# A change to a kernel

A Trainium2 kernel in Tile. Each change is traced through the code before it is run; then its result is given, and at the end why.

## The inputs

From the reference program:

~~~python
kernel_name = 'mk_decoder_postln_d2_seqx_r4_9d2732'
~~~

The reference program's inputs, by name, type and shape:

~~~text
x: float32 [4, 512, 256]
ctx_512: float32 [4, 1601, 128]
L0_attn_in_proj_weight: float32 [768, 256]
L0_attn_in_proj_bias: float32 [768]
L0_attn_out_proj_weight: float32 [256, 256]
L0_attn_out_proj_bias: float32 [256]
L0_xattn_Wq: float32 [256, 256]
L0_xattn_bq: float32 [256]
L0_xattn_Wk: float32 [128, 256]
L0_xattn_bk: float32 [256]
L0_xattn_Wv: float32 [128, 256]
L0_xattn_bv: float32 [256]
L0_ffn_w_router: float32 [16, 256]
L0_ffn_gate_up_proj: float32 [16, 256, 1024]
L0_ffn_down_proj: float32 [16, 512, 256]
L0_ffn_w_gate: float32 [512, 256]
L0_ffn_w_up: float32 [512, 256]
L0_ffn_w_down: float32 [256, 512]
L1_attn_wq_w: float32 [256, 256]
L1_attn_wq_b: float32 [256]
L1_attn_wk_w: float32 [256, 256]
L1_attn_wk_b: float32 [256]
L1_attn_wv_w: float32 [256, 256]
L1_attn_wv_b: float32 [256]
L1_attn_wo_w: float32 [256, 256]
L1_attn_wo_b: float32 [256]
L1_xattn_Wq: float32 [256, 256]
L1_xattn_bq: float32 [256]
L1_xattn_Wk: float32 [128, 256]
L1_xattn_bk: float32 [256]
L1_xattn_Wv: float32 [128, 256]
L1_xattn_bv: float32 [256]
L1_xattn_Wo: float32 [256, 256]
L1_xattn_bo: float32 [256]
L1_ffn_Wq: float32 [256, 256]
L1_ffn_routers: float32 [255, 256]
L1_ffn_leaf_keys: float32 [256, 256]
L1_ffn_leaf_values: float32 [256, 256]
L1_ffn_Wout_w: float32 [256, 256]
L1_ffn_Wout_b: float32 [256]
~~~

## The kernel

This version passes the check below. Parts that the changes do not touch are left out, as marked.

~~~python
from contextlib import ExitStack
import concourse.bass as bass
import concourse.tile as tile
from concourse import mybir
from concourse._compat import with_exitstack
F32 = mybir.dt.float32
I32 = mybir.dt.int32
U32 = mybir.dt.uint32
AF = mybir.ActivationFunctionType
ALU = mybir.AluOpType
AX = mybir.AxisListType
PSUM = bass.MemoryType.PSUM
DRAM = bass.MemoryType.DRAM
P = 128
D = 256
# ... lines 16 to 18 left out
NT = 16
# ... lines 20 to 24 left out
NE = 16
F = 512
NS = 31
# ... lines 28 to 31 left out
C_COS, C_SIN, C_IE, C_IT, C_IP = 896, 1408, 1920, 1936, 1968
# ... lines 33 to 39 left out
        self.deps, self.take, self.lanes, self.mode = deps, take, lanes, mode
        self.releases, self.users, self.slot = [], 0, None
        self.start = self.end = self.on = None
class Plan:
# ... lines 44 to 49 left out
    def add(self, eng, cost, prio, fn, deps=(), take=(), free=(), lanes=None, mode="full"):
# ... lines 51 to 54 left out
    def hold(self, name, pr, deps=()):
        before = self.turns.get(name)
        n = self.add("none", 0.0, pr, None, [*deps, *([before] if before else [])], take=[name])
        self.turns[name] = n
        return n
# ... lines 60 to 63 left out
    def turn(self, options, mode, drained, burst, away):
        rows = [o for o in options if o[1].mode == "row"]
        rest = [o for o in options if o[1].mode != "row" and o[3] <= drained + 0.15]
# ... lines 67 to 73 left out
    def run(self, tc):
        left, after, ready, released = {}, {}, {}, {}
# ... lines 76 to 83 left out
        free = {e: 0.0 for e in self.LAT}
        row, last, mode, burst, away = [0.0] * 4, 0.0, None, 0, 0.0
        todo = len(self.nodes)
        with tc.manual_schedule():
            while todo:
                best = None
                for queue in ready.values():
                    queue.sort(key=lambda n: (n.prio, n.i))
                    options = []
                    for n in queue[: self.LOOK]:
                        s = max([d.end + self.LAT[d.on] for d in n.deps], default=0.0)
                        ok = True
                        for p in n.take:
# ... lines 97 to 105 left out
                        if on == "pe":
                            if n.mode != mode or n.lanes is None:
                                s = max(s, max(row) + (0.1 if n.mode != mode else 0.0))
                            else:
                                s = max(s, max(row[x] for x in n.lanes))
# ... lines 111 to 114 left out
                        options.append((s, n, on, r))
                    if not options:
                        continue
                    if options[0][2] == "pe":
                        options = self.turn(options, mode, max(row), burst, away)
# ... lines 120 to 126 left out
                for p in n.take:
# ... lines 128 to 130 left out
                if on == "pe":
                    if n.mode == "row":
# ... lines 133 to 135 left out
                    for x in n.lanes or range(4):
                        row[x] = n.end
# ... lines 138 to 142 left out
                for x in n.releases:
                    released[x] = max(released.get(x, 0.0), n.end + self.LAT[on])
                    x.users -= 1
                    if x.users == 0:
                        for p in x.take:
                            self.pools[p][x.slot] = released[x]
                for m in after.get(n, ()):
                    left[m] -= 1
                    if not left[m]:
                        ready.setdefault(m.eng, []).append(m)
# ... lines 153 to 164 left out
def tile_decoder(ctx: ExitStack, tc: tile.TileContext, a, out):
# ... lines 166 to 169 left out
    dr = ctx.enter_context(tc.tile_pool(name="dr", bufs=1, space=DRAM))
# ... lines 171 to 173 left out
        return pso.tile([P, 512], F32, tag="one", name=name)
    def const(name, shape, src, pool=None):
        t = (pool or cp).tile(shape, F32, tag=name, name=name)
        nc.sync.dma_start(t, src)
# ... lines 178 to 181 left out
    XB = [xp.tile([P, 4, D], F32, tag=f"x{b}", name=f"x{b}") for b in range(NB)]
    X = [XB[i // 4][:, i % 4, :] for i in range(NT)]
    XT = [xp.tile([P, 2, L], F32, tag=f"xT{c}", name=f"xT{c}") for c in range(NB)]
    consts = cp.tile([P, NCONST], F32, tag="consts", name="consts")
    ident = consts[:, C_ID : C_ID + P]
    rows = cp.tile([P, NROW], F32, tag="rows", name="rows")
    cols = cp.tile([P, 24], F32, tag="cols", name="cols")
    ctxT = [cp.tile([P, LC], F32, tag=f"ctxT{b}", name=f"ctxT{b}") for b in range(NB)]
# ... lines 190 to 196 stand in the diff
    def copy(on, dst, src):
        if on == "act":
            nc.scalar.copy(dst, src)
        else:
            nc.vector.tensor_copy(dst, src)
    def layernorm(tiles, ys, transposed=True, store=False):
        n = len(tiles)
# ... lines 204 to 213 left out
        for k, i in enumerate(tiles):
            nc.vector.tensor_scalar(
                X[i], ys[k], mv[:, k, 0:1], rs[:, k : k + 1], ALU.subtract, ALU.mult
            )
            if store:
                nc.sync.dma_start(out[i * P : (i + 1) * P, :], X[i])
# ... lines 220 to 222 left out
        for k, i in enumerate(tiles):
            for c in range(2):
                nc.tensor.transpose(pt[:, c, k, :], X[i][:, c * P : (c + 1) * P], ident)
        for k, i in enumerate(tiles):
            nc.scalar.copy(XT[i // 4][:, :, (i % 4) * P : (i % 4 + 1) * P], pt[:, :, k, :])
    def add_row(tiles, row):
        for i in tiles:
            nc.gpsimd.tensor_tensor(X[i], X[i], row, ALU.add)
    def project_tokens(tiles, lhsT, w, name):
        ys = []
        for k0 in range(0, len(tiles), 2):
# ... lines 234 to 239 left out
            for k in (k0, k0 + 1):
                y = yp.tile([P, D], F32, tag=f"y{k}", name=f"{name}_y{k}")
                nc.vector.tensor_tensor(y, po[:, k - k0, :], X[tiles[k]], ALU.add)
                ys.append(y)
        return ys
    def front():
        plan = Plan()
        N, hold = plan.add, plan.hold
        with tc.tile_pool(name="fr", bufs=1) as fr, tc.tile_pool(name="frp", bufs=1, space=PSUM) as frp:
            def slots(name, n, shape):
                plan.pool(name, n)
                return [fr.tile(shape, F32, tag=f"{name}{i}", name=f"{name}{i}") for i in range(n)]
            plan.pool("one", 8)
            ONE = [frp.tile([P, 512], F32, tag=f"one{i}", name=f"one{i}") for i in range(8)]
            w_in = fr.tile([P, 2, 768], F32, tag="w_in", name="w_in")
            b_in = fr.tile([P, 768], F32, tag="b_in", name="b_in")
            w_out0 = fr.tile([P, 2, D], F32, tag="w_out0", name="w_out0")
            wqT0 = fr.tile([P, 2, D], F32, tag="wqT0", name="wqT0")
# ... lines 258 to 264 stand in the diff
                for s in range(NB):
                    nc.sync.dma_start(XT[s], a["xT"][:, s * L : (s + 1) * L].rearrange("(c p) t -> p c t", p=P))
                nc.sync.dma_start(consts, a["consts"])
                nc.scalar.dma_start(rows, a["rows"].partition_broadcast(P))
                for b in range(NB):
                    nc.scalar.dma_start(XB[b], a["x"][b * L : (b + 1) * L, :].rearrange("(k p) d -> p k d", p=P))
                nc.scalar.dma_start(cols, a["cols"])
                for t, n in ((w_out0, "w_out0"), (wqT0, "wqT0"), (wkT0, "wkT0"), (w_rt, "w_router")):
                    nc.sync.dma_start(t, a[n].rearrange("(c p) n -> p c n", p=P))
                nc.sync.dma_start(wv0, a["L0_xattn_Wv"])
# ... lines 275 to 284 stand in the diff
            CX, CXT = slots("cx", 1, [P, 4, D]), slots("cxT", 1, [P, 2, 4, P])
            Y, ST, MV, SD = (slots(n, 2, sh) for n, sh in (
                ("y", [P, 4, D]), ("st", [P, 4, 6]), ("mv", [P, 4, 2]), ("sd", [P, 4])))
            Q, CQ = slots("q", 2, [P, 4, P]), slots("cq", 2, [P, 4])
            PE_, PT, PC = slots("pe", 7, [P, 512]), slots("pT", 2, [P, NKT, P]), slots("pc", 2, [P, P])
            PM, NM, PS = slots("pm", 3, [P, 4]), slots("nm", 3, [P, 2]), slots("ps", 3, [P, 5])
            plan.pool("tile", 2)
            wm = fr.tile([P, 2, KD], F32, tag="wm", name="wm")
            qb = fr.tile([P, 1], F32, tag="qb", name="qb")
            u = fr.tile([P, 2], F32, tag="u", name="u")
            bqk = fr.tile([P, 1], F32, tag="bqbk", name="bqbk")
            lg = fr.tile([P, 4, NE], F32, tag="lg", name="lg")
            top = fr.tile([P, 4, 8], F32, tag="top", name="top")
            ix = fr.tile([P, 4, 8], U32, tag="ix", name="ix")
            bqs = fr.tile([P, 2, P], F32, tag="bqs", name="bqs")
            def weights(n):
                o = ONE[n.slot]
                for m in range(2):
                    ms = slice(m * P, (m + 1) * P)
                    for c in range(2):
                        mm(o[:, ms], wqT0[:, c, ms], wkT0[:, c, :], c, 2)
                for m in range(2):
                    for c in range(2):
                        mm(o[:, 256 + m : 257 + m], wqT0[:, c, m * P : (m + 1) * P], cols[:, 2 + c : 3 + c], c, 2)
                for c in range(2):
                    mm(o[:, 258:259], wkT0[:, c, :], cols[:, c : c + 1], c, 2)
                for c in range(2):
                    mm(o[:, 259:260], bqs[:, c, :], cols[:, 2 + c : 3 + c], c, 2)
# ... lines 313 to 318 left out
            bc = N("dve", 0.4, 0.5, lambda n: nc.vector.tensor_copy(
                bqs, cols[:, 0:2].unsqueeze(2).to_broadcast([P, 2, P])))
            wp = N("pe", 3.0, 0.5, weights, [bc], take=["one"])
            ready = N("dve", 1.0, 0.5, weights_out, [wp], free=[wp])
            def norm(pos, bt, y, parts, extra):
                st, mv, sd = hold("st", pos), hold("mv", pos), hold("sd", pos)
                stats = []
                for s in range(4):
                    def stat(n, s=s):
                        nc.vector.bn_stats(ST[st.slot][:, s, :], Y[y.slot][:, s, :])
                        nc.vector.bn_aggr(MV[mv.slot][:, s, :], ST[st.slot][:, s, :])
                    stats.append(N("dve", 0.59, pos, stat, [st, mv, *parts[s]]))
                va = N("dve", 0.2, pos, lambda n: nc.vector.tensor_scalar_add(
                    SD[sd.slot], MV[mv.slot][:, :, 1], EPS), [sd, *stats], free=[st])
                sq = N("act", 2.9, pos, lambda n: nc.scalar.activation(SD[sd.slot], SD[sd.slot], AF.Sqrt), [va])
                r = N("dve", 0.2, pos, lambda n: nc.vector.reciprocal(SD[sd.slot], SD[sd.slot]), [sq])
                done = []
                for s in range(4):
                    x = N("dve", 0.41, pos, lambda n, s=s: nc.vector.tensor_scalar(
                        XB[s][:, bt, :], Y[y.slot][:, s, :], MV[mv.slot][:, s, 0:1], SD[sd.slot][:, s : s + 1],
                        ALU.subtract, ALU.mult), [r], free=[y, mv, sd])
                    def turn(n, s=s):
                        for c in range(2):
                            nc.tensor.transpose(ONE[n.slot][:, c * P : (c + 1) * P],
                                                XB[s][:, bt, c * P : (c + 1) * P], ident)
                    t = N("pe", 0.23, pos, turn, [x], take=["one"])
                    done.append(N("act", 0.36, pos, lambda n, s=s, t=t: nc.scalar.copy(
                        XT[s][:, :, bt * P : (bt + 1) * P],
                        ONE[t.slot][:, :256].rearrange("p (c k) -> p c k", c=2)), [t], free=[t]))
                    extra(s, x, t)
                return done
            def attention(bt, pos):
                ts = slice(bt * P, (bt + 1) * P)
                qk, v = hold("qk", pos), hold("v", pos)
                got_qk, got_v = [], []
                for s in range(4):
                    def lin(n, s=s):
                        for c in range(2):
                            mm(ONE[n.slot], XT[s][:, c, ts], w_in[:, c, :512], c, 2)
                    def lin_v(n, s=s):
                        for c in range(2):
                            mm(ONE[n.slot][:, :D], XT[s][:, c, ts], w_in[:, c, 512:], c, 2)
                    p = N("pe", cost_mm(1024), pos + 0.05 * s, lin, [qk], take=["one"])
                    got_qk.append(N("dve", dve(512), pos + 0.05 * s, lambda n, s=s, p=p: nc.vector.tensor_tensor(
                        QK[qk.slot][:, :, s, :], ONE[p.slot].rearrange("p (w n) -> p w n", w=2),
                        b_in[:, :512].rearrange("p (w n) -> p w n", w=2), ALU.add), [p], free=[p]))
                    p = N("pe", cost_mm(512), pos + 0.2 + 0.05 * s, lin_v, [v], take=["one"])
                    got_v.append(N("dve", dve(256), pos + 0.2 + 0.05 * s, lambda n, s=s, p=p: nc.vector.tensor_tensor(
                        V[v.slot][:, s, :], ONE[p.slot][:, :D], b_in[:, 512:], ALU.add), [p], free=[p]))
                sc, mx, su = hold("sc", pos), hold("mx", pos), hold("sum", pos)
                scores = []
                for s in range(4):
                    pr = hold("pr", pos + 0.1 + 0.05 * s)
                    def products(n, s=s, pr=pr):
                        (nc.vector if n.on == "dve" else nc.gpsimd).tensor_tensor(
                            PR[pr.slot], QK[qk.slot][:, 1], QK[qk.slot][:, 0, s, :].unsqueeze(1).to_broadcast([P, 4, D]),
                            ALU.mult)
                    m = N("dve|pool", (1.5, 2.6), pos + 0.2 + 0.05 * s, products, [pr, *got_qk])
                    scores.append(N("dve", 1.21, pos + 0.22 + 0.05 * s, lambda n, s=s, pr=pr: nc.vector.tensor_reduce(
                        SC[sc.slot][:, s].rearrange("p t h -> p (t h)"),
                        PR[pr.slot].rearrange("p t (h d) -> p (t h) d", h=H), AX.X, ALU.add), [sc, m], free=[pr]))
                plan.frees(scores[-1], [qk])
                pm = pos + 0.4
                def shifted(n):
                    t = SC[sc.slot]
                    nc.vector.tensor_reduce(MX[mx.slot], t.rearrange("p s t h -> p s h t"), AX.X, ALU.max)
                    nc.vector.tensor_tensor(t, t, MX[mx.slot].unsqueeze(2).to_broadcast([P, 4, 4, H]), ALU.subtract)
                sh = N("dve", 1.0, pm, shifted, [mx, *scores], free=[mx])
                ex = N("act", 0.42, pm, lambda n: nc.scalar.activation(
                    SC[sc.slot], SC[sc.slot], AF.Exp, scale=HD**-0.5), [sh])
                def scaled(n):
# ... lines 390 to 396 left out
                for s in range(4):
# ... lines 398 to 405 left out
                    def added(n, s=s, w=w):
                        e = nc.vector if n.on == "dve" else nc.gpsimd
                        t = PR[w.slot]
                        e.tensor_tensor(t[:, 0:2], t[:, 0:2], t[:, 2:4], ALU.add)
                        e.tensor_tensor(CX[cx.slot][:, s, :], t[:, 0], t[:, 1], ALU.add)
                    sums.append(N("dve|pool", (1.2, 2.0), pos + 0.52 + 0.05 * s, added, [m, cx], free=[w]))
                turned = []
                for c in range(2):
# ... lines 414 to 417 left out
                    t = N("pe", 0.46, pos + 0.7, turn, [cxT, *sums], take=["one"], free=[cx])
                    turned.append(N("act|dve", (act(512), dve(512)), pos + 0.7, lambda n, c=c, t=t: copy(
                        n.on, CXT[cxT.slot][:, c].rearrange("p s t -> p (s t)"), ONE[t.slot]), [t], free=[t]))
                parts = []
                for h in range(2):
                    def proj(n, h=h):
                        for s in (2 * h, 2 * h + 1):
                            for c in range(2):
                                mm(ONE[n.slot][:, (s % 2) * D : (s % 2 + 1) * D], CXT[cxT.slot][:, c, s, :],
                                   w_out0[:, c, :], c, 2)
                    p = N("pe", cost_mm(1024), pos + 0.75, proj, turned, take=["one"], free=[cxT])
                    for s in (2 * h, 2 * h + 1):
                        parts.append([N("dve", dve(256), pos + 0.75, lambda n, s=s, p=p: nc.vector.tensor_tensor(
                            Y[y.slot][:, s, :], ONE[p.slot][:, (s % 2) * D : (s % 2 + 1) * D], XB[s][:, bt, :],
                            ALU.add), [p, y, *biased[4 * s + bt]], free=[p])])
                def residual(s, x, t):
                    r = N("pool", 0.74, pos + 0.9, lambda n: nc.gpsimd.tensor_tensor(
                        XB[s][:, bt, :], XB[s][:, bt, :], rows[:, R_V0 : R_V0 + D], ALU.add), [t])
                    biased[4 * s + bt] = [r]
                return norm(pos + 0.8, bt, y, parts, residual)
            def cross(bt, pos, xts):
                ts = slice(bt * P, (bt + 1) * P)
                q, cq, y = hold("q", pos), hold("cq", pos), hold("y", pos)
                def proj(n):
                    for s in range(4):
                        for c in range(2):
                            mm(ONE[n.slot][:, s * P : (s + 1) * P], wm[:, c, :], XT[s][:, c, ts], c, 2)
                def proj_c(n):
                    for s in range(4):
                        for c in range(2):
                            mm(ONE[n.slot][:, s : s + 1], XT[s][:, c, ts], u[:, c : c + 1], c, 2)
                p = N("pe", 1.8, pos, proj, [q, ready, *xts], take=["one"])
                qs = N("act", act(512) + 0.09, pos, lambda n, p=p: nc.scalar.activation(
                    Q[q.slot].rearrange("p s t -> p (s t)"), ONE[p.slot], AF.Identity, bias=qb[:, 0:1]), [p], free=[p])
                p = N("pe", 1.6, pos + 0.01, proj_c, [cq, ready, *xts], take=["one"])
                cs = N("dve", 0.2, pos + 0.01, lambda n, p=p: nc.vector.tensor_scalar_add(
                    CQ[cq.slot], ONE[p.slot][:, :4], bqk[:, 0:1]), [p], free=[p])
                parts = []
                for s in range(4):
                    ps = pos + 0.05 + 0.22 * s
                    tok, pm, nm, sm_ = (hold(n, ps) for n in ("tile", "pm", "nm", "ps"))
                    banks, maxes = [], []
                    for i, k0 in enumerate(range(0, LC, 512)):
                        k1 = min(k0 + 512, LC)
                        b = N("pe", cost_mm(k1 - k0) + 0.05, ps, lambda n, s=s, k0=k0, k1=k1: mm(
                            ONE[n.slot][:, : k1 - k0], Q[q.slot][:, s, :], ctxT[s][:, k0:k1]), [tok, qs], take=["one"])
                        banks.append(b)
                        maxes.append(N("dve", dve(k1 - k0), ps, lambda n, b=b, i=i, pm=pm, k0=k0, k1=k1: nc.vector.tensor_reduce(
                            PM[pm.slot][:, i : i + 1], ONE[b.slot][:, : k1 - k0], AX.X, ALU.max), [b, pm]))
                    plan.frees(banks[-1], [q])
                    def shift(n, s=s, pm=pm, nm=nm):
                        c, t = CQ[cq.slot][:, s : s + 1], NM[nm.slot]
                        nc.vector.tensor_reduce(t[:, 0:1], PM[pm.slot], AX.X, ALU.max)
                        nc.vector.tensor_tensor(t[:, 0:1], t[:, 0:1], c, ALU.add)
# ... lines 472 to 474 left out
                    for i, k0 in enumerate(range(0, LC, 512)):
                        k1 = min(k0 + 512, LC)
                        w = hold("pe", ps)
# ... lines 478 to 481 left out
                        exps.append((w, e))
                    def inverse(n, sm_=sm_):
                        t = PS[sm_.slot]
                        nc.vector.tensor_reduce(t[:, 4:5], t[:, 0:4], AX.X, ALU.add)
                        nc.vector.reciprocal(t[:, 4:5], t[:, 4:5])
                    inv = N("dve", 0.36, ps + 0.1, inverse, [e for _, e in exps])
                    pT = hold("pT", ps)
                    turned = []
                    for i in range(4):
# ... lines 491 to 496 left out
                        t = N("pe", 0.115 * len(tt), ps + 0.05, turn, [exps[i][1], pT], take=["one"], free=[exps[i][0]])
                        turned.append(N("act|dve", (act(P * len(tt)), dve(P * len(tt))), ps + 0.05,
# ... lines 499 to 502 left out
                    pc = hold("pc", ps)
                    def weigh(n, s=s, pT=pT):
                        for t in range(NKT):
                            kn = kt_size(t)
                            mm(ONE[n.slot][:, :P], ctxN[s][:kn, t, :], PT[pT.slot][:kn, t, :], t, NKT)
                    wt = N("pe", 0.225 * NKT + 0.1, ps + 0.1, weigh, [pc, *turned], take=["one"], free=[pT, tok])
                    co = N("act|dve", (act(P), dve(P)), ps + 0.1, lambda n, pc=pc, wt=wt: copy(
                        n.on, PC[pc.slot], ONE[wt.slot][:, :P]), [wt], free=[wt])
                    po = N("pe", cost_mm(D), ps + 0.1, lambda n, pc=pc: mm(ONE[n.slot][:, :D], PC[pc.slot], wv0),
                           [co], take=["one"], free=[pc])
# ... lines 513 to 519 stand in the diff
                            mm(ONE[n.slot][:, s * NE : (s + 1) * NE], XT[s][:, c, ts], w_rt[:, c, :], c, 2)
                p = N("pe", 0.9, pos + 1.1, logits, xts, take=["one"])
                def first(n):
                    nc.vector.tensor_copy(lg, ONE[p.slot][:, : 4 * NE].rearrange("p (i e) -> p i e", e=NE))
                    for k in range(4):
                        nc.vector.max(top[:, k, :], lg[:, k, :])
                    for k in range(4):
                        nc.vector.max_index(ix[:, k, :], top[:, k, :], lg[:, k, :])
                    nc.vector.tensor_copy(best[:, 0, bt::NB], top[:, :, 0])
                    nc.vector.tensor_copy(best[:, 1, bt::NB], ix[:, :, 0])
                N("dve", 1.7, pos + 1.1, first, [p], free=[p])
            biased = {}
            for bt in range(4):
                for s in range(4):
                    biased[4 * s + bt] = [N("pool", 0.74, bt - 0.5, lambda n, s=s, bt=bt: nc.gpsimd.tensor_tensor(
                        XB[s][:, bt, :], XB[s][:, bt, :], rows[:, R_OUT0 : R_OUT0 + D], ALU.add))]
            for bt in range(4):
                xts = attention(bt, float(bt))
                cross(bt, bt + 1.0, xts)
# ... lines 539 to 541 left out
    def late(name, src):
        k, n = src.shape
        c = k // P
        t = cp1.tile([P, c, n] if c > 1 else [P, n], F32, tag=name, name=name)
        return t, src.rearrange("(c p) n -> p c n", p=P) if c > 1 else src
# ... lines 547 to 551 left out
    def experts():
        plan = Plan()
        N, hold = plan.add, plan.hold
        with tc.tile_pool(name="mi", bufs=1) as mi, tc.tile_pool(name="mip", bufs=1, space=PSUM) as mip:
            def slots(name, n, shape):
                plan.pool(name, n)
                return [mi.tile(shape, F32, tag=f"{name}_{i}", name=f"{name}_{i}") for i in range(n)]
            def et(name, shape, dt=F32):
                return mi.tile(shape, dt, tag=name, name=name)
# ... lines 561 to 571 stand in the diff
            iota_e = consts[:, C_IE : C_IE + NE]
            iota_t = consts[:, C_IT : C_IT + NS]
            iota_p = consts[:, C_IP : C_IP + 1]
            bvs = et("bvs", [P, 2, 2, P])
            score, oh = et("score", [P, NT]), et("oh", [P, NT, NE])
# ... lines 577 to 582 stand in the diff
                nc.vector.tensor_tensor(
                    oh, iota_e.unsqueeze(1).to_broadcast([P, NT, NE]), best[:, 1].unsqueeze(2).to_broadcast([P, NT, NE]),
                    ALU.is_equal)
            mo = N("pool", 0.2, 0.0, lambda n: nc.gpsimd.memset(ones, 1.0))
            o_ = N("dve", 0.6, 0.0, one_hot)
            def counts(n):
                for w, m in enumerate((tri, ones)):
                    mm(ONE[n.slot][:, w * 256 : (w + 1) * 256], m, oh)
            pc = N("pe", 0.9, 0.0, counts, [o_, mo], take=["one"])
            def places(n):
                nc.vector.tensor_copy(rc, ONE[pc.slot].rearrange("p (w i e) -> p w i e", w=2, e=NE))
                nc.vector.memset(base[:, 0, :], 0.0)
                for i in range(NT):
                    nc.vector.tensor_tensor(base[:, i + 1, :], base[:, i, :], rc[:, 1, i, :], ALU.add)
                nc.vector.tensor_scalar_add(nti, base[:, NT, :], float(P - 1))
                nc.vector.tensor_single_scalar(nti, nti, 7, ALU.arith_shift_right)
                nc.vector.tensor_copy(ntf, nti)
                nc.vector.tensor_copy(end[:, 0:1], ntf[:, 0:1])
                for e in range(1, NE):
                    nc.vector.tensor_tensor(end[:, e : e + 1], end[:, e - 1 : e], ntf[:, e : e + 1], ALU.add)
            def tiles_of(n):
                nc.vector.tensor_tensor(
                    ge, iota_t.unsqueeze(2).to_broadcast([P, NS, NE]), end.unsqueeze(1).to_broadcast([P, NS, NE]),
                    ALU.is_ge)
                nc.vector.tensor_reduce(wrow, ge, AX.X, ALU.add)
                nc.vector.tensor_scalar(wrow, wrow, float(NE - 1), float(P), ALU.min, ALU.mult)
                nc.vector.tensor_scalar_add(wrow, wrow, iota_p)
                nc.vector.tensor_copy(widx, wrow)
            def dests(n):
                nc.vector.tensor_tensor(first, end, ntf, ALU.subtract)
                nc.vector.tensor_scalar_mul(first, first, float(P))
                nc.vector.tensor_tensor(place, rc[:, 0], base[:, :NT, :], ALU.add)
                nc.vector.tensor_tensor(place, place, first.unsqueeze(1).to_broadcast([P, NT, NE]), ALU.add)
                nc.vector.tensor_tensor(place, place, oh, ALU.mult)
                nc.vector.tensor_reduce(destf, place, AX.X, ALU.add)
                nc.vector.tensor_copy(dest, destf)
# ... lines 619 to 636 stand in the diff
                hs = hold("hs", pr)
                hid = []
                for f in range(4):
                    banks = []
                    for w in range(2):
                        def up(n, b=b, f=f, w=w):
                            for c in range(2):
                                mm(ONE[n.slot], w_sgu[:, c, w * F + f * P : w * F + (f + 1) * P], XT[b][:, c, :], c, 2)
                        banks.append(N("pe", cost_mm(1024), pr + f, up, [hs], take=["one"]))
                    s = hold("ss", pr + f)
                    e = N("act", act(512), pr + f, lambda n, s=s, p=banks[0]: nc.scalar.activation(
                        SS[s.slot], ONE[p.slot], AF.Silu), [s, banks[0]], free=[banks[0]])
                    hid.append(N("dve", dve(512), pr + f, lambda n, s=s, p=banks[1], hs=hs, f=f: nc.vector.tensor_tensor(
                        HS[hs.slot][:, f, :], SS[s.slot], ONE[p.slot], ALU.mult), [e, banks[1]], free=[banks[1], s]))
                for k in range(4):
                    def down(n, k=k, hs=hs):
                        for f in range(4):
# ... lines 654 to 660 stand in the diff
            for t in range(NS):
                pr = 0.2 + t
                wg, wd, xs, xst, he, ye = (hold(n, pr - 3) for n in ("wgu", "wdn", "xs", "xsT", "he", "ye"))
                def fetch(n, w, src, t=t):
                    nc.gpsimd.indirect_dma_start(
                        out=w.rearrange("p c n -> p (c n)"), out_offset=None, in_=src,
                        in_offset=bass.IndirectOffsetOnAxis(ap=widx[:, t : t + 1], axis=0))
                fg = N("pool", 0.95, pr - 3, lambda n, fetch=fetch, wg=wg: fetch(n, WGU[wg.slot], gu_rows), [wg, wi])
# ... lines 669 to 677 stand in the diff
                p = N("pe", 0.24, pr - 0.6, turn, [ld, xst], take=["one"], free=[xs])
                cx = N("act|dve", (act(256), dve(256)), pr - 0.6, lambda n, p=p, xst=xst: copy(
                    n.on, XST[xst.slot].rearrange("p c t -> p (c t)"), ONE[p.slot][:, :256]), [p], free=[p])
                banks = []
                for w in range(2):
                    def up(n, w=w, wg=wg, xst=xst):
                        for j in range(4):
                            for c in range(2):
                                f0 = w * F + j * P
                                mm(ONE[n.slot][:, j * P : (j + 1) * P], WGU[wg.slot][:, c, f0 : f0 + P], XST[xst.slot][:, c, :], c, 2)
                    banks.append(N("pe", 1.8, pr, up, [fg, cx], take=["one"], free=[wg, xst]))
                s = hold("sg", pr)
                e = N("act", act(512), pr, lambda n, s=s, p=banks[0]: nc.scalar.activation(
                    SG[s.slot], ONE[p.slot], AF.Silu), [s, banks[0]], free=[banks[0]])
                h = N("dve", dve(512), pr, lambda n, s=s, p=banks[1], he=he: nc.vector.tensor_tensor(
                    HE[he.slot].rearrange("p j t -> p (j t)"), SG[s.slot], ONE[p.slot], ALU.mult),
                    [e, he, banks[1]], free=[banks[1], s])
                def down(n, he=he, wd=wd):
                    for j in range(4):
                        mm(ONE[n.slot][:, :D], HE[he.slot][:, j, :], WDN[wd.slot][:, j, :], j, 4)
                p = N("pe", cost_mm(1024), pr + 0.4, down, [h, fd], take=["one"], free=[he, wd])
                cy = N("act|dve", (act(256), dve(256)), pr + 0.4, lambda n, p=p, ye=ye: copy(
                    n.on, YE[ye.slot], ONE[p.slot][:, :D]), [p, ye], free=[p])
                st = N("sp", 0.4, pr + 0.4, lambda n, t=t, ye=ye: nc.sync.dma_start(
                    ys_dram[t * P : (t + 1) * P, :], YE[ye.slot]), [cy])
                back.append(N("dma", 0.4, pr + 0.4, None, [st], free=[ye]))
            for i, (t, src) in enumerate(LATE):
                N("sp", 0.4, 12.0 + i, lambda n, t=t, src=src: nc.sync.dma_start(t, src), [back[10 + i]])
            for k, (wo, r) in enumerate(((wo1, R_O1), (wo2, R_O2))):
                bv = N("dve", 0.4, 26.0, lambda n, k=k: nc.vector.tensor_copy(
                    bvs[:, k], cols[:, 20 + 2 * k : 22 + 2 * k].unsqueeze(2).to_broadcast([P, 2, P])))
                def fold(n, k=k, wo=wo):
                    for c in range(2):
                        mm(ONE[n.slot][:, :D], bvs[:, k, c, :], wo[:, c, :], c, 2)
                p = N("pe", cost_mm(512), 26.0, fold, [bv, back[25]], take=["one"])
                N("dve", dve(256), 26.0, lambda n, r=r, p=p: nc.vector.tensor_tensor(
                    rows[:, r : r + D], rows[:, r : r + D], ONE[p.slot][:, :D], ALU.add), [p], free=[p])
            plan.run(tc)
    experts()
    def heads(psum):
        plan = Plan()
        with tc.tile_pool(name="h1", bufs=1) as h1, \
                tc.tile_pool(name="hps", bufs=1, space=PSUM) as hps:
# ... lines 721 to 723 left out
            def slots(name, n, shape):
                plan.pool(name, n)
                return [h1.tile(shape, F32, tag=f"{name}{i}", name=f"{name}{i}") for i in range(n)]
            ONE, ACC = bank("one", 7), bank("acc", 1)
            QT, QA = slots("qT", 2, [P, L]), slots("qa", 2, [P, L])
            KT = slots("kT", 3, [P, LC])
            VV = slots("v", 2, [P, NKT, H // 2, 32])
            PE_ = slots("pe", 10, [P, L])
            NM, MX = slots("nm", 2, [P, 4, 4, 32]), slots("mx", 2, [P, 4, 4, 4])
            MM = slots("m", 2, [P, 4, 4])
            OO, RS = slots("o", 2, [P, L]), slots("rs", 2, [P, 4, 4])
            CAT, CT = slots("cat", 2, [P, 4, D]), slots("ct", 1, [P, 2, 4, P])
            YY = slots("y", 1, [P, 4, D])
            ST, MV = slots("lst", 1, [P, 4, 6]), slots("lmv", 1, [P, 4, 2])
            SD = slots("lsd", 1, [P, 4])
            junk = h1.tile([P, L], F32, tag="junk", name="junk")
            Q0, RT = slots("q0", 2, [P, L]), slots("rt", 2, [P, L])
# ... lines 741 to 744 left out
            N, hold = plan.add, plan.hold
# ... lines 746 to 753 left out
            def biased(on, dst, src, bias):
                if on == "act":
                    nc.scalar.activation(dst, src, AF.Identity, bias=bias)
                else:
                    nc.vector.tensor_scalar_add(dst, src, bias)
            def values(cross, b, half, pr, after):
                v = hold("v", pr, after)
# ... lines 761 to 763 left out
                for t0 in range(0, NKT if cross else 4, 4):
                    nt = min(4, (NKT if cross else 4) - t0)
                    def proj(n, t0=t0, nt=nt):
                        for t in range(nt):
# ... lines 768 to 770 left out
                            if cross:
                                mm(pv, ctxT[b][:, ts], wv[:, hs])
                            else:
                                for c in range(2):
                                    mm(pv, XT[b][:, c, ts], wv[:, c, hs], c, 2)
                    p = N("pe", cost_mm(nt * P * (1 if cross else 2)) + 0.05 * nt, pr + t0 * 0.06, proj, [v, *after], take=["one"])
# ... lines 777 to 780 left out
                    out.append(N("act|dve", (act(nt * P), dve(nt * P)), pr + t0 * 0.06, evac, [p], free=[p]))
# ... lines 782 to 792 left out
            def head_group(cross, b, g, pos, vals, after):
# ... lines 794 to 841 left out
                for i, (j, m, prods) in enumerate(units):
# ... lines 843 to 845 left out
                    def score(n, prods=prods, js=js, w=w):
# ... lines 847 to 880 left out
                for t in range(nkt):
# ... lines 882 to 884 left out
                    for i, j in enumerate((2, 3, 0, 1)):
# ... lines 886 to 888 left out
                        def score(n, t=t, kn=kn, q0=q0, js=js):
# ... lines 890 to 931 left out
                def scaled(n):
# ... lines 933 to 939 left out
            def norm(b, pos, y, parts, row):
                st, mv, sd = hold("lst", pos), hold("lmv", pos), hold("lsd", pos)
                stats = []
                for kq in range(4):
                    def stat(n, kq=kq):
                        nc.vector.bn_stats(ST[st.slot][:, kq, :], YY[y.slot][:, kq, :])
                        nc.vector.bn_aggr(MV[mv.slot][:, kq, :], ST[st.slot][:, kq, :])
                    stats.append(N("dve", 0.6, pos, stat, [parts[kq], st, mv]))
                va = N("dve", 0.2, pos, lambda n: nc.vector.tensor_scalar_add(SD[sd.slot], MV[mv.slot][:, :, 1], EPS),
                       [sd, *stats], free=[st])
                sq = N("act", 2.9, pos, lambda n: nc.scalar.activation(SD[sd.slot], SD[sd.slot], AF.Sqrt), [va])
                rc = N("dve", 0.2, pos, lambda n: nc.vector.reciprocal(SD[sd.slot], SD[sd.slot]), [sq])
                norms = []
                for kq in range(4):
                    norms.append(N("dve", 0.47, pos, lambda n, kq=kq: nc.vector.tensor_scalar(
                        XB[b][:, kq, :], YY[y.slot][:, kq, :], MV[mv.slot][:, kq, 0:1], SD[sd.slot][:, kq : kq + 1],
                        ALU.subtract, ALU.mult), [rc]))
                plan.frees(norms[-1], [y, mv, sd])
                xt = []
                for c in range(2):
                    def turn_x(n, c=c):
                        for kq in range(4):
                            nc.tensor.transpose(ONE[n.slot][:, kq * P : (kq + 1) * P],
                                                XB[b][:, kq, c * P : (c + 1) * P], ident)
                    px = N("pe", 0.46, pos, turn_x, norms, take=["one"])
                    xt.append(N("act|dve", (act(L), dve(L)), pos, lambda n, c=c, px=px: copy(
                        n.on, XT[b][:, c, :], ONE[px.slot]), [px], free=[px]))
                rw = N("pool", pool(1024), pos, lambda n: nc.gpsimd.tensor_tensor(
                    XB[b], XB[b], rows[:, row : row + D].unsqueeze(1).to_broadcast([P, 4, D]), ALU.add), xt)
                added[b] = rw
                return xt
            def finish(cross, b, pos, cats, cat):
# ... lines 972 to 983 left out
                parts, prods = [], []
# ... lines 985 to 997 left out
            def begin(b, pos):
                y = hold("y", pos)
                parts = []
                for kq in range(4):
                    i = 4 * b + kq
                    g = N("pool", 0.98, pos, lambda n, i=i, kq=kq: nc.gpsimd.indirect_dma_start(
                        out=YY[y.slot][:, kq, :], out_offset=None, in_=ys_dram,
                        in_offset=bass.IndirectOffsetOnAxis(ap=dest[:, i : i + 1], axis=0)), [y])
# ... lines 1006 to 1028 left out
    with tc.tile_pool(name="f2", bufs=2) as f2:
        for b in range(NB):
# ... lines 1031 to 1058 left out
            for level in range(8):
                n = 2**level
                new = f2.tile([P, 4, n, 2], F32, tag=f"lp{level}", name=f"lp{level}")
                for side, (p, eng) in enumerate(((left, nc.gpsimd), (gate, nc.vector))):
                    if lp is None:
                        eng.tensor_copy(new[:, :, :, side], p[:, :, 0:1])
                    else:
                        eng.tensor_tensor(
# ... lines 1067 to 1069 left out
                            ALU.mult,
# ... lines 1071 to 1098 left out
def _constants():
    import numpy as np
    c = np.zeros((P, NCONST), np.float32)
    r = np.arange(P)
    c[:, C_ID : C_ID + P] = np.eye(P)
# ... lines 1104 to 1108 left out
    c[:, C_MQK + L - P : C_MQK + L] = np.where(r[:, None] >= r[None, :], 0.0, NEG)
    scale = np.float32(ROPE_BASE) ** (2 * np.arange(8, dtype=np.float32) / HD)
    angle = np.arange(L, dtype=np.float32)[None, :] / scale[:, None].astype(np.float32)
    c[:, C_COS : C_COS + L] = 1.0
    for j in range(4):
        for d in range(16):
            c[32 * j + d, C_COS : C_COS + L] = np.cos(angle[d % 8])
            c[32 * j + d, C_SIN : C_SIN + L] = np.sin(angle[d % 8])
    c[:, C_IE : C_IE + NE] = np.arange(NE)
    c[:, C_IT : C_IT + NS] = np.arange(NS)
    c[:, C_IP] = r
    return c
def _spread(w, one=None):
    import numpy as np
    w = w.reshape(-1, H, HD)
    o = np.zeros((w.shape[0], H, 32), w.dtype)
# ... lines 1125 to 1128 left out
def _layout(i):
    import numpy as np
    def T(w):
        return np.ascontiguousarray(np.asarray(w).T)
    i = {k: np.asarray(v) for k, v in i.items()}
# ... lines 1134 to 1136 left out
    o["ctxT"] = np.ascontiguousarray(i["ctx_512"].transpose(0, 2, 1))
    ctx = np.zeros((NB, NKT * P, KD), np.float32)
    ctx[:, :LC] = i["ctx_512"]
    o["ctxN"] = np.ascontiguousarray(ctx.reshape(NB, NKT, P, KD).transpose(0, 2, 1, 3)).reshape(NB, P, NKT * KD)
    o["wqT0"], o["wkT0"] = T(i["L0_xattn_Wq"]), T(i["L0_xattn_Wk"])
    o["w_in0"] = T(i["L0_attn_in_proj_weight"].reshape(H, 3, HD, D).transpose(1, 0, 2, 3).reshape(768, D))
    o["b_in0"] = np.ascontiguousarray(
# ... lines 1144 to 1146 left out
    for n, c in (("gate_up", 2), ("down", 4)):
        w = i[f"L0_ffn_{n}_proj"]
        o[f"L0_ffn_{n}_proj"] = np.ascontiguousarray(w.reshape(NE, c, P, -1).transpose(0, 2, 1, 3))
# ... lines 1150 to 1153 left out
    o["w_shared_gu"] = np.concatenate([T(i["L0_ffn_w_gate"]), T(i["L0_ffn_w_up"])], axis=1)
# ... lines 1155 to 1160 left out
    o["w_fo"] = T(i["L1_ffn_Wout_w"])
    o["rows"] = np.concatenate([
        i["L0_attn_out_proj_bias"], i["L0_xattn_bv"], i["L1_attn_wo_b"], i["L1_xattn_bo"],
        i["L1_ffn_Wout_b"],
    ])
    cols = [i["L0_xattn_bq"], i["L0_xattn_bk"], _spread(i["L1_attn_wq_b"])[0],
            _spread(i["L1_attn_wk_b"], 1.0)[0], _spread(i["L1_xattn_bq"])[0],
# ... lines 1168 to 1173 stand in the diff
    from concourse.bass_utils import run_bass_kernel_spmd
    nc = bacc.Bacc("TRN2", target_bir_lowering=False, num_devices=1)
    arrays, aps = {}, {}
    for name, v in _layout(inputs).items():
        arrays[f"in_{name}"] = v
        aps[name] = nc.dram_tensor(
            f"in_{name}", v.shape, mybir.dt.from_np(v.dtype), kind="ExternalInput"
# ... lines 1181 to 1186 left out
~~~

## The check

Each version is built for the chip and then run in the instruction-level simulator with its race detector on. The run must end, and the outputs must be finite and agree with the reference within bounds. A version can fail by a data race, a semaphore race, a deadlock, NaN or inf, wrong values, a read of memory that it has not written, or a refusal by the build. The simulator fills memory that was never written with NaN and refuses most reads of bytes that still belong to an earlier tile. Tile gives a tile its slot at its first write; tiles of one tag take their slots in the order in which the code first writes them, while other ready work may be reordered; a deadlock over slots is found when the kernel is built.

## Change 1, to the kernel above

~~~diff
--- before.py
+++ after.py
@@ -190,7 +190,7 @@
     w_rt = cp.tile([P, 2, NE], F32, tag="w_rt", name="w_rt")
     best = cp.tile([P, 2, NT], F32, tag="best", name="best")
     dest = cp.tile([P, NT], I32, tag="dest", name="dest")
-    xs_dram = dr.tile([NS * P, D], F32, tag="xs", name="xs_dram")
+    x_dram = dr.tile([NT * P, D], F32, tag="x0", name="x_dram")
     ys_dram = dr.tile([NS * P, D], F32, tag="ys", name="ys_dram")
     def mm(out, lhsT, rhs, c=0, n=1):
         nc.tensor.matmul(out, lhsT, rhs, start=c == 0, stop=c == n - 1)
@@ -258,7 +258,6 @@
             wkT0 = fr.tile([P, 2, KD], F32, tag="wkT0", name="wkT0")
             wv0 = fr.tile([P, D], F32, tag="wv0", name="wv0")
             ctxN = [fr.tile([P, NKT, KD], F32, tag=f"ctxN{b}", name=f"ctxN{b}") for b in range(NB)]
-            zero = fr.tile([P, D], F32, tag="zero", name="zero")
             with tc.manual_schedule():
                 nc.sync.dma_start(w_in, a["w_in0"].rearrange("(c p) n -> p c n", p=P))
                 nc.scalar.dma_start(b_in, a["b_in0"].partition_broadcast(P))
@@ -275,10 +274,6 @@
                 for b in range(NB):
                     nc.sync.dma_start(ctxT[b], a["ctxT"][b])
                     nc.sync.dma_start(ctxN[b].rearrange("p t c -> p (t c)"), a["ctxN"][b])
-                nc.gpsimd.memset(zero, 0.0)
-                nc.sync.dma_start(
-                    xs_dram.rearrange("(t p) d -> p t d", p=P), zero.unsqueeze(1).to_broadcast([P, NS, D])
-                )
             QK, V = slots("qk", 2, [P, 2, 4, D]), slots("v", 2, [P, 4, D])
             PR = slots("pr", 4, [P, 4, D])
             SC, MX, SUM = slots("sc", 2, [P, 4, 4, H]), slots("mx", 2, [P, 4, H]), slots("sum", 2, [P, 4, H])
@@ -513,7 +508,10 @@
                     parts.append([N("dve", 0.49, ps + 0.1, lambda n, s=s, po=po, sm_=sm_: nc.vector.scalar_tensor_tensor(
                         Y[y.slot][:, s, :], ONE[po.slot][:, :D], PS[sm_.slot][:, 4:5], XB[s][:, bt, :],
                         ALU.mult, ALU.add), [po, inv, y, *biased[4 * s + bt]], free=[po, sm_])])
-                xts = norm(pos + 1.05, bt, y, parts, lambda s, x, t: None)
+                def keep(s, x, t):
+                    i = 4 * s + bt
+                    N("sp", 0.4, pos + 1.05, lambda n: nc.sync.dma_start(x_dram[i * P : (i + 1) * P, :], X[i]), [x])
+                xts = norm(pos + 1.05, bt, y, parts, keep)
                 def logits(n):
                     for s in range(4):
                         for c in range(2):
@@ -561,11 +559,13 @@
             plan.pool("one", 8)
             ONE = [mip.tile([P, 512], F32, tag=f"e_one{i}", name=f"e_one{i}") for i in range(8)]
             w_sgu, w_sdn = et("w_sgu", [P, 2, 2 * F]), et("w_sdn", [P, 4, D])
+            iota = et("iota", [P, P + NT])
             with tc.manual_schedule():
                 for t, n in ((w_sgu, "w_shared_gu"), (w_sdn, "w_shared_down")):
                     nc.sync.dma_start(t, a[n].rearrange("(c p) n -> p c n", p=P))
+                nc.scalar.dma_start(iota, a["iota"])
             WGU, WDN = slots("wgu", 4, [P, 2, 2 * F]), slots("wdn", 4, [P, 4, D])
-            XS, XST = slots("xs", 3, [P, 2, P]), slots("xsT", 3, [P, 2, P])
+            XS, XST = slots("xs", 4, [P, 2, P]), slots("xsT", 3, [P, 2, P])
             SG, HE = slots("sg", 2, [P, L]), slots("he", 3, [P, 4, P])
             YE, HS, SS = slots("ye", 2, [P, D]), slots("hs", 1, [P, 4, L]), slots("ss", 2, [P, L])
             tri = consts[:, C_TRI : C_TRI + P]
@@ -577,6 +577,8 @@
             ones, rc, base = et("ones", [P, P]), et("rc", [P, 2, NT, NE]), et("base", [P, NT + 1, NE])
             nti, ntf, end, first = et("nti", [P, NE], I32), et("ntf", [P, NE]), et("end", [P, NE]), et("first", [P, NE])
             place, destf = et("place", [P, NT, NE]), et("destf", [P, NT])
+            dti, dtf, dpf = et("dti", [P, NT], I32), et("dtf", [P, NT]), et("dpf", [P, NT])
+            tok, scs = et("tok", [P, NS], I32), et("scs", [P, NS])
             ge, wrow, widx = et("ge", [P, NS, NE]), et("wrow", [P, NS]), et("widx", [P, NS], I32)
             sig = N("act", 1.6, 0.0, lambda n: nc.scalar.activation(score, best[:, 0], AF.Sigmoid))
             def one_hot(n):
@@ -619,18 +621,39 @@
             pl = N("dve", 7.0, 0.0, places, [pc], free=[pc])
             ds = N("dve", 2.6, 0.0, dests, [pl])
             wi = N("dve", 2.1, 0.0, tiles_of, [pl])
-            sent, scaled = [], []
-            homes = [hold("wgu", -1.0), hold("wgu", -1.0)]
-            for i in range(NT):
-                def row(i=i):
-                    return WGU[homes[i // 8].slot].rearrange("p c (k d) -> p (c k) d", d=D)[:, i % 8, :]
-                sc = N("dve", 0.42, 0.1, lambda n, i=i, row=row: nc.vector.tensor_scalar_mul(
-                    row(), X[i], score[:, i : i + 1]), [homes[i // 8], sig])
-                scaled.append(sc)
-                g = N("pool", 0.98, 0.1, lambda n, i=i, row=row: nc.gpsimd.indirect_dma_start(
-                    out=xs_dram, out_offset=bass.IndirectOffsetOnAxis(ap=dest[:, i : i + 1], axis=0),
-                    in_=row(), in_offset=None), [sc, ds])
-                sent.append(N("dma", 0.5, 0.1, None, [g], free=[homes[i // 8]]))
+            slot, own = hold("wgu", -1.0), hold("wdn", -1.0)
+            def split(n):
+                nc.vector.tensor_single_scalar(dti, dest, 7, ALU.arith_shift_right)
+                nc.vector.tensor_copy(dtf, dti)
+                nc.vector.tensor_scalar_mul(dpf, dtf, -float(P))
+                nc.vector.tensor_tensor(dpf, dpf, destf, ALU.add)
+            def hot(n):
+                t = WGU[slot.slot].rearrange("p c (k s) -> p (c k) s", s=P)
+                nc.vector.tensor_tensor(
+                    t, iota[:, :P].unsqueeze(1).to_broadcast([P, NT, P]), dpf.unsqueeze(2).to_broadcast([P, NT, P]),
+                    ALU.is_equal)
+            def owner(n):
+                t = WDN[own.slot].rearrange("p c d -> p (c d)")[:, : NT * 2 * NS].rearrange(
+                    "p (i w t) -> p i w t", i=NT, w=2)
+                nc.vector.tensor_tensor(
+                    t[:, :, 0, :], iota_t.unsqueeze(1).to_broadcast([P, NT, NS]),
+                    dtf.unsqueeze(2).to_broadcast([P, NT, NS]), ALU.is_equal)
+                nc.vector.tensor_tensor(t[:, :, 1, :], t[:, :, 0, :], score.unsqueeze(2).to_broadcast([P, NT, NS]), ALU.mult)
+                nc.vector.tensor_tensor(
+                    t[:, :, 0, :], t[:, :, 0, :], iota[:, P:].unsqueeze(2).to_broadcast([P, NT, NS]), ALU.mult)
+            def source(n):
+                h = WGU[slot.slot].rearrange("p c (k s) -> p (c k) s", s=P)
+                o = WDN[own.slot].rearrange("p c d -> p (c d)")
+                for i in range(NT):
+                    mm(ONE[n.slot][:, : 2 * NS], h[:, i, :], o[:, i * 2 * NS : (i + 1) * 2 * NS], i, NT)
+            def sources(n):
+                nc.vector.tensor_copy(tok, ONE[so.slot][:, :NS])
+                nc.vector.tensor_copy(scs, ONE[so.slot][:, NS : 2 * NS])
+            sp_ = N("dve", 0.75, 0.0, split, [ds])
+            ow = N("dve", 2.1, 0.0, owner, [sp_, own, sig])
+            ho = N("dve", 2.3, 0.0, hot, [sp_, slot])
+            so = N("pe", 3.6, 0.0, source, [ho, ow], take=["one"], free=[slot, own])
+            sr = N("dve", 0.4, 0.0, sources, [so], free=[so])
             shared = [[] for _ in range(NB)]
             for b in range(NB):
                 pr = 0.5 + 7.0 * b
@@ -654,7 +677,7 @@
                             mm(ONE[n.slot][:, :D], HS[hs.slot][:, f, k * P : (k + 1) * P], w_sdn[:, f, :], f, 4)
                     p = N("pe", cost_mm(1024), pr + 4 + k, down, hid, take=["one"], free=[hs])
                     shared[b].append(N("dve", dve(256), pr + 4 + k, lambda n, i=4 * b + k, p=p: nc.vector.tensor_tensor(
-                        X[i], X[i], ONE[p.slot][:, :D], ALU.add), [p, scaled[4 * b + k]], free=[p]))
+                        X[i], X[i], ONE[p.slot][:, :D], ALU.add), [p], free=[p]))
             gu_rows = a["L0_ffn_gate_up_proj"].rearrange("e p c n -> (e p) (c n)")
             dn_rows = a["L0_ffn_down_proj"].rearrange("e p c n -> (e p) (c n)")
             back = []
@@ -669,9 +692,12 @@
                 fg = N("dma", 3.1, pr - 3, None, [fg])
                 fd = N("pool", 0.95, pr - 3, lambda n, fetch=fetch, wd=wd: fetch(n, WDN[wd.slot], dn_rows), [wd, wi])
                 fd = N("dma", 1.6, pr - 3, None, [fd])
-                ld = N("sp", 0.4, pr - 1, lambda n, t=t, xs=xs: nc.sync.dma_start(
-                    XS[xs.slot].rearrange("p c d -> p (c d)"), xs_dram[t * P : (t + 1) * P, :]), [xs, *sent])
-                ld = N("dma", 0.4, pr - 1, None, [ld])
+                ld = N("pool", 0.95, pr - 3, lambda n, t=t, xs=xs: nc.gpsimd.indirect_dma_start(
+                    out=XS[xs.slot].rearrange("p c d -> p (c d)"), out_offset=None, in_=x_dram,
+                    in_offset=bass.IndirectOffsetOnAxis(ap=tok[:, t : t + 1], axis=0)), [xs, sr])
+                ld = N("dma", 0.5, pr - 3, None, [ld])
+                ld = N("dve", 0.42, pr - 1, lambda n, t=t, xs=xs: nc.vector.tensor_scalar_mul(
+                    XS[xs.slot], XS[xs.slot], scs[:, t : t + 1]), [ld])
                 def turn(n, xs=xs):
                     for c in range(2):
                         nc.tensor.transpose(ONE[n.slot][:, c * P : (c + 1) * P], XS[xs.slot][:, c, :], ident)
@@ -1168,6 +1194,9 @@
             _spread(i["L1_xattn_bk"], 1.0)[0], i["L1_attn_wv_b"], i["L1_xattn_bv"]]
     o["cols"] = T(np.concatenate([c.reshape(-1, P) for c in cols]))
     o["consts"] = _constants()
+    o["iota"] = np.concatenate([
+        np.broadcast_to(np.arange(P, dtype=np.float32), (P, P)),
+        (np.arange(NT)[None, :] * P + np.arange(P)[:, None]).astype(np.float32)], axis=1)
     return o
 def kernel(**inputs):
     import concourse.bacc as bacc
~~~

### Trace

1. The hunks in order.
- DRAM tile `xs_dram` [3968, 256] gives way to `x_dram` [2048, 256], tag `x0`.
- The `zero` tile, its memset and the zero fill of `xs_dram` go.
- `cross` gets `keep`, an SP store of X[i] to `x_dram`.
- `experts` gets the `iota` tile, [P, 144], loaded on the scalar queue; pool `xs` goes from 3 to 4.
- New small tiles are `dti`, `dtf`, `dpf`, `tok`, `scs`.
- The 16 scale-and-scatter pairs become `split`, `owner`, `hot`, `source`, `sources`, on one `wgu` slot, one `wdn` slot and one PSUM bank.
- The shared add drops its dependence on `scaled[...]`.
- The tile load becomes a gather by `tok`, then a DVE scale by `scs`.
- `_layout` adds `iota`.

2. Does `keep` store the right value? `X[i]` is `XB[i // 4][:, i % 4, :]`. With `i = 4 * s + bt`: s=0, bt=0 gives XB[0][:,0]; s=1, bt=2 gives i=6, XB[1][:,2]; s=3, bt=3 gives i=15, XB[3][:,3]. The node depends on `[x]`, the normalising write `XB[s][:, bt, :]`. `i` is local to each call, and `bt` is the argument of that `cross` call, so the lambda does not pick up a later value. The 16 calls cover rows 0..2047. The attention norm of the same bt passes `residual`, not `keep`, so only the final value is stored.

3. Could a later write to X overtake that store? The next printed writer is `X[i], X[i], ONE[p.slot][:, :D]` in `experts`, which no longer waits on `scaled`. The removed wait protected the scaling read of X inside `experts`, and that read is gone. A remaining reader is the store traced in `front`, before `experts()` traces its adds. Both use the tile XB, so the access history gives the add a wait on the store's completion. The suspicion ends there.

4. Who writes `x_dram` before the gather? The gather has `in_=x_dram` and plan dependencies `[xs, sr]`, neither naming the stores. The stores lie earlier in program order and `x_dram` is a pool tile, so the read-after-write comes from its access history; all 16 stores must land. The Trainium skill's DMA page says a shared engine or queue does not order two DMAs and only the completion semaphore does, which is the wait generated here. The gather traced on GpSimd is the indirect form, which belongs there.

5. Shapes of the borrowed slots. A `wgu` slot is [P, 2, 1024], so `(k s)` with s=128 gives k=8 and `(c k)`=16=NT: 2048 elements, exactly full. A `wdn` slot has 4*256=1024 elements; `NT * 2 * NS` = 16*2*31 = 992, and the split i=16, w=2 leaves t=31. For i=0 `source` reads columns 0..61, for i=8 496..557, for i=15 930..991. Columns 992..1023 are neither written nor read. Every w plane is written before `source`: w=0 by is_equal, then w=1 from w=0, then w=0 times token number. w=1 is taken before w=0 is overwritten, so the score is not multiplied by the token number.

6. Does the inversion give the right token? `dest` is int32; the shift by 7 gives the tile, `dtf` its float, and `dpf = destf - 128*dtf` the position. For dest 300: 2, then -256+300=44. The matmul contracts over the token's partition and accumulates over i with `start` at i=0 and stop at i=15. Hence out[44, 2] is the token number, out[44, 31+2] its score. `iota[:, P:]` holds `i*128 + p`, matching row i*P+p of `x_dram`. Destinations are distinct, so each sum has at most one nonzero term, at most 2047, and it converts to I32 exactly. The gather's `tok[:, t : t + 1]` is indexed per position s, as the output layout demands.

7. What of unused positions, once covered by the zero fill? Their columns sum to zero: `tok`=0 and `scs`=0. The gather reads row 0, a finite written row, and the scale makes it 0. Indices stay within 0..2047. No NaN enters by this path.

8. PSUM. The group occupies 62 fp32 columns, 248 bytes, inside one 2 KiB bank held through `take=["one"]`. `sources` depends on `so` and frees it. The PSUM page of the Trainium skill has the first matmul clear the written-bits of its bank; no other group holds that bank meanwhile. Both evacuations are on DVE, from PSUM to SBUF, legal there. `so` is looked up at run time, and no printed line rebinds it; the same holds for `slot` and `own`.

9. Slot pools and waits. `hold("wgu", -1.0)` and `hold("wdn", -1.0)` precede the 31 holds of the loop in each chain. Both are freed by `so`, whose inputs are `ho` and `ow`. Those need only `split`, `sig`, and the two holds. Nothing in that chain needs an expert fetch, so with 4 slots each the chain finishes. The first fetch into a reused slot also gets a write-after-read wait on the matmuls from the tile history. For `xs`: t=0..3 take 4 slots; t=4 waits for the transpose of t=0, which needs gather, scale and `xst`; `xst` is freed by `up`, which needs `fg`. The order follows t, with no edge backwards. Each engine's stream is emitted in the order of the simulated run, where dependencies come before users.

10. The scale before the transpose: `XS[xs.slot]` in place, [P, 2, P], with `scs` [P, 1] fp32, both SBUF. It depends on the DMA node `ld` and the transpose depends on the scale through rebound `ld`. The lambda takes `t` and `xs` as defaults. The gather output view has 256 elements, equal to a row of `x_dram`.

11. Other operands. `iota[:, :P].unsqueeze(1)` and `dpf.unsqueeze(2)` both broadcast to [P, 16, 128]; `iota_t` and `dtf` to [P, 16, 31]. All are DVE on SBUF. `a["iota"]` is [128, 128+16] float32 and becomes an input, because `kernel` iterates over `_layout`. The load is traced before its users. Growth in `experts` is about 576 + 1024 + 192 + 248 bytes before padding; LC, NCONST and the late weights are not printed, so a total cannot be formed. `front` shrinks by 1 KiB.

12. Forecast. No step found a fault. The riskiest new access is the gather from `x_dram`, whose plan node names no store; `dr.tile([NT * P, D], ...)` makes it a tracked tile, and `keep` writes all 16 row blocks first. The remaining doubt is unseen space and left-out lines of the planner. A pass is expected.

Verdict before the run: it passes the check (chance of passing: 88 in 100).

### Result

The version passed the check.

## Why change 1 passed

A near version was refused by the build:

~~~text
AssertionError: assertion failed: matches!(ap.space(py)?, MemoryType::SB | MemoryType::PSUM)
  line 742, in tile_decoder: experts()
  line 741, in experts: plan.run(tc)
  line 142, in run: n.fn(n)
  line 650, in sources: nc.vector.tensor_copy(src, ONE[so.slot][:, :NS])
~~~

From that version to this one:

~~~diff
--- before.py
+++ after.py
@@ -579,5 +579,5 @@
             place, destf = et("place", [P, NT, NE]), et("destf", [P, NT])
             dti, dtf, dpf = et("dti", [P, NT], I32), et("dtf", [P, NT]), et("dpf", [P, NT])
-            src, scs = et("src", [P, NS], I32), et("scs", [P, NS])
+            tok, scs = et("tok", [P, NS], I32), et("scs", [P, NS])
             ge, wrow, widx = et("ge", [P, NS, NE]), et("wrow", [P, NS]), et("widx", [P, NS], I32)
             sig = N("act", 1.6, 0.0, lambda n: nc.scalar.activation(score, best[:, 0], AF.Sigmoid))
@@ -648,5 +648,5 @@
                     mm(ONE[n.slot][:, : 2 * NS], h[:, i, :], o[:, i * 2 * NS : (i + 1) * 2 * NS], i, NT)
             def sources(n):
-                nc.vector.tensor_copy(src, ONE[so.slot][:, :NS])
+                nc.vector.tensor_copy(tok, ONE[so.slot][:, :NS])
                 nc.vector.tensor_copy(scs, ONE[so.slot][:, NS : 2 * NS])
             sp_ = N("dve", 0.75, 0.0, split, [ds])
@@ -695,5 +695,5 @@
                 ld = N("pool", 0.95, pr - 3, lambda n, t=t, xs=xs: nc.gpsimd.indirect_dma_start(
                     out=XS[xs.slot].rearrange("p c d -> p (c d)"), out_offset=None, in_=x_dram,
-                    in_offset=bass.IndirectOffsetOnAxis(ap=src[:, t : t + 1], axis=0)), [xs, sr])
+                    in_offset=bass.IndirectOffsetOnAxis(ap=tok[:, t : t + 1], axis=0)), [xs, sr])
                 ld = N("dma", 0.5, pr - 3, None, [ld])
                 ld = N("dve", 0.42, pr - 1, lambda n, t=t, xs=xs: nc.vector.tensor_scalar_mul(
~~~

The easiest place to break was the name of the I32 index tile, which `sources` writes and each gather reads. Both are closures run from `plan.run(tc)` at the end of `experts()`, and Python looks a captured name up at call time.

In the near version that tile was `src`. After `sources` is defined, `for i, (t, src) in enumerate(LATE):` assigns `src` in the same function scope, before `plan.run(tc)`. When `nc.vector.tensor_copy(src, ONE[so.slot][:, :NS])` finally ran, `src` was the last late weight's source. The filling of `LATE` is not printed, but `late` returns `t, src` and the loop passes `src` to `nc.sync.dma_start(t, src)`. The message fits a DRAM operand: the assertion requires `MemoryType::SB | MemoryType::PSUM`. The deciding rule is the code's late binding; the message supplies the operand-space rule.

This version differs only in the three lines where `src` is now spelled `tok`. No printed line of `experts()` rebinds `tok`; the `tok` in `cross` is local there. `fetch` has its own parameter `src`, and the late-load lambda binds `src=src`, so neither is affected by the loop.

The gather is ordered by `xs` on its slot, by `sr` on indices and by the tracked `x_dram` tile on data.

The trace in hindsight. The forecast was right. Steps 4 to 7 decided it: tracked stores before the gather, slot shapes, the inversion, zero scales for empty positions. The recount agrees: 2048 elements in the `wgu` slot, 992 of 1024 in `wdn`, 62 columns or 248 bytes of PSUM, and growth of 576, 1024, 192 and 248 bytes.

Step 8 tested run-time lookup for `so`, `slot` and `own`, yet never for `tok` or `scs`; the near version broke at the tile now named `tok`, while `scs` had the same name in both. Steps 11 and 12 left space and the planner's unprinted lines open; the pass settles both for the build and simulator. A chip run is not run.

To carry over. When a change adds names that deferred closures look up when the plan runs, check each one against every later assignment in the same function, loop targets such as `(t, src)` included.
